# A change to a kernel

A Trainium2 kernel in raw Bass. Each change is traced through the code before it is run; then its result is given, and at the end why.

## The inputs

From the reference program:

~~~python
kernel_name = 'mk_macaron_d2_jaxref_r8_f7df9a'
~~~

The reference program's inputs, by name, type and shape:

~~~text
L0_attn_x: float32 [2, 1024, 256]
L0_attn_ln1_g: float32 [256]
L0_attn_ln1_b: float32 [256]
L0_attn_ln2_g: float32 [256]
L0_attn_ln2_b: float32 [256]
L0_attn_tm_decay: float32 [256]
L0_attn_tm_first: float32 [256]
L0_attn_tm_mk: float32 [1, 1, 256]
L0_attn_tm_mv: float32 [1, 1, 256]
L0_attn_tm_mr: float32 [1, 1, 256]
L0_attn_Wk: float32 [256, 256]
L0_attn_Wv: float32 [256, 256]
L0_attn_Wr: float32 [256, 256]
L0_attn_Wo: float32 [256, 256]
L0_attn_cm_mk: float32 [1, 1, 256]
L0_attn_cm_mr: float32 [1, 1, 256]
L0_attn_Wkey: float32 [1024, 256]
L0_attn_Wval: float32 [256, 1024]
L0_attn_Wcr: float32 [256, 256]
L0_ffn_gate_w: float32 [256, 8]
L0_ffn_w_gate: float32 [8, 256, 176]
L0_ffn_w_up: float32 [8, 256, 176]
L0_ffn_w_down: float32 [8, 176, 256]
L0_ffn_sw_gate: float32 [256, 352]
L0_ffn_sw_up: float32 [256, 352]
L0_ffn_sw_down: float32 [352, 256]
L1_attn_W_in: float32 [768, 256]
L1_attn_b_in: float32 [768]
L1_attn_W_out: float32 [256, 256]
L1_attn_b_out: float32 [256]
L1_ffn_gate_w: float32 [256, 32]
L1_ffn_wg: float32 [32, 256, 96]
L1_ffn_wu: float32 [32, 256, 96]
L1_ffn_wd: float32 [32, 96, 256]
L1_ffn_sg: float32 [256, 192]
L1_ffn_su: float32 [256, 192]
L1_ffn_sd: float32 [192, 256]
~~~

## The kernel

This version passes the check below. Parts that the changes do not touch are left out, as marked.

~~~python
import math
from contextlib import ExitStack
import concourse.bass as bass
from concourse import mybir
F32 = mybir.dt.float32
F32R = mybir.dt.float32r
I32 = mybir.dt.int32
ACT = mybir.ActivationFunctionType
ALU = mybir.AluOpType
AX = mybir.AxisListType
P = 128
D = 256
# ... lines 13 to 16 left out
NB = NTOK // BT
# ... lines 18 to 28 left out
class Layer:
    def __init__(self, experts, top, width, parts):
        self.E, self.K, self.H, self.parts = experts, top, width, parts
# ... lines 32 to 34 left out
        self.TILES = (NTOK * top + experts * (P - 1)) // P
        self.PAIRS = -(-self.TILES // 2)
        self.ROWS = 2 * self.PAIRS * P
        self.NG = NT * top
        self.early = [min(self.PAIRS, (top * (t + 1) + experts) // 2) for t in range(TT)]
    def tiles_in(self, i):
        return min(2, self.TILES - 2 * i)
LY = [Layer(8, 2, 176, 2), Layer(32, 6, 96, 1)]
LAYER = [LY[0], LY[0], LY[1], LY[1]]
PAIR0 = [0, LY[0].PAIRS, 2 * LY[0].PAIRS, 2 * LY[0].PAIRS + LY[1].PAIRS]
GATHER0 = [0, NB * LY[0].NG, 2 * NB * LY[0].NG, 2 * NB * LY[0].NG + NB * LY[1].NG]
# ... lines 46 to 89 left out
def program(nc, x_in, w0s, w0e, wsq, wa0, w1, wsh1, win, wout, gate0, gate1, vecs, rope, bcol, brow, ident_in, tri_in, cvec_in, xd, yd, out):
# ... lines 91 to 107 left out
    with ExitStack() as ctx:
# ... lines 109 to 253 left out
        YB, A_BANK, B_BANK = 0, 4, 6
# ... lines 255 to 298 left out
        scattered = [sem(f"scattered{f}") for f in range(4)]
# ... lines 300 to 406 left out
        def _(sp):
# ... lines 408 to 428 left out
            def tiles(f, between=None):
# ... lines 430 to 436 left out
                sp.wait_ge(scattered[f], 16 * NB * ly.NG)
# ... lines 438 to 487 left out
        def _(pool):
# ... lines 489 to 506 left out
            def scatter_tile(f, t):
# ... lines 508 to 514 left out
                for k in range(ly.K):
                    nc.gpsimd.indirect_dma_start(xd[f // 2][:, :], bass.IndirectOffsetOnAxis(ap=slot_of[:, t, k:k + 1], axis=0),
                                                 xnt[:, t, :], None).then_inc(scattered[f], 16)
# ... lines 518 to 1463 left out
        def _(dve):
# ... lines 1465 to 1635 left out
            def experts(f, bank):
                dve.wait_ge(RT.erow, f + 1)
                if f == 3:
                    copy(emap2[0:1, 0:2 * LAYER[f].PAIRS], ps[0:1, bank, P:P + 2 * LAYER[f].PAIRS])
                copy(emap[0:1, 0:2 * LAYER[f].PAIRS], ps[0:1, bank, 0:2 * LAYER[f].PAIRS]).then_inc(RT.emap, 1)
# ... lines 1641 to 1652 left out
                for i in range(2):
                    st.do(nc.vector.tensor_reduce(wt[:, tiles_of(b), k + i], eq[i][:, :, 0:E], AX.X, ALU.add))
                st.sync()
                if k + 2 == K:
                    stt(wt[:, tiles_of(b), 0:K], wt[:, tiles_of(b), 0:K], 0.5, tot[:, 1, tiles_of(b)].unsqueeze(2).broadcast_to([P, NT, K]),
                        ALU.mult, ALU.mult).then_inc(RT.wt, 1)
            def prod(ch):
                if ch.kind == "c":
                    return
                dve.wait_ge(CK.silu, ch.i + 1)
                rows = S_of[ch.kind][0:ch.H, ch.i % 2, :]
                tt(rows, rows, ps[0:ch.H, ch.bank + 1, :], ALU.mult).then_inc(CK.prod, 1)
            def low_hidden(ch):
                dve.wait_ge(CK.hi, ch.i + 1)
                hl = HL_of[ch.kind]
                tt(hl[0:ch.H, 1, ch.i % 2, :], S_of[ch.kind][0:ch.H, ch.i % 2, :], hl[0:ch.H, 0, ch.i % 2, :].bitcast(F32), ALU.subtract).then_inc(CK.lo, 1)
            def finish(ch):
                rows = XT[:, tiles_of(ch.b), :].rearrange("p a d -> p (a d)")
                sums = ps[:, YB:YB + 2, :].rearrange("p a n -> p (a n)")
                dve.wait_ge(CK.down, ch.i + 1)
                if ch.kind == "c":
                    gate = SR[:, ch.b % 2].rearrange("p a d -> p (a d)")
                    dve.wait_ge(A0.sr, ch.b + 1)
                    dve.wait_ge(A0.xx, ch.b + 1)
                    st.do(stt(gate, gate, 1.0, sums, ALU.add, ALU.mult))
                    st.sync()
                    stt(rows, gate, 0.5, rows, ALU.mult, ALU.add).then_inc(CK.sum, 1)
                else:
                    stt(rows, sums, 0.5, rows, ALU.mult, ALU.add).then_inc(CK.sum, 1)
            def shared(f, b):
                chunks = RUN["s", f, b][0]
                for i, ch in enumerate(chunks):
                    prod(ch)
                    if i:
                        low_hidden(chunks[i - 1])
                low_hidden(chunks[-1])
                finish(chunks[-1])
            def gathered(f, m):
                t, k, n = gather_of(f, m)
                if m % LAYER[f].NG == 0:
                    dve.wait_ge(RT.wt, NB * f + t // NT + 1)
                    dve.wait_ge(CK.sum, GROUP["s", f, t // NT] + 1)
                dve.wait_ge(g_landed[n % G_RING], 16 * (n // G_RING + 1))
                if k > 0:
                    dve.wait_ge(g_used, n)
                stt(XT[:, t, :], G[:, n % G_RING, :], wt[:, t, k:k + 1], XT[:, t, :], ALU.mult, ALU.add).then_inc(g_used, 1)
            def gathered_all(f, first=0, end=None):
                for m in range(first, NB * LAYER[f].NG if end is None else end):
                    gathered(f, m)
            def tiles(f, per_pair, after, beside=None, ahead=None, between=None):
                ly = LAYER[f]
                q0, q1 = PAIR0[f], PAIR0[f] + ly.PAIRS
                lag = 1 if f < 2 else 2
                done = [0]
                def gated(q):
                    dve.wait_ge(TL.silu, q + 1)
                    m = ly.tiles_in(q - q0)
                    bank = up_bank(f, q)
                    if f < 2:
                        src = ps[:, bank:bank + m, ly.H:2 * ly.H]
                    else:
                        src = ps[:, bank, 0:2 * m * ly.H].rearrange("p (a u h) -> p a u h", a=m, u=2)[:, :, 1, :]
                    tt(hid[:, q % 2, 0:m, 0:ly.H], hid[:, q % 2, 0:m, 0:ly.H], src, ALU.mult).then_inc(TL.hid, 1)
                def rows(q):
                    dve.wait_ge(TL.down, q + 1)
                    if q >= Y_RING:
                        dve.wait_ge(TL.sent[q % Y_RING], 16 * (q // Y_RING))
                    m = ly.tiles_in(q - q0)
                    copy(yo[:, q % Y_RING, 0:m].rearrange("p a d -> p (a d)"), ps[:, down_bank(f, q), 0:m * D]).then_inc(TL.y, 1)
                def h_low3(q):
                    dve.wait_ge(TL.hT, q + 1)
                    if q >= 2:
                        dve.wait_ge(TL.down, q - 1)
                    n = ly.tiles_in(q - q0) * P
                    part = lambda v: hTp[0:ly.part, q % 2, v].rearrange("p a t -> p (a t)")[:, 0:n]
                    tt(part(1), ps[0:ly.part, 2, 0:n], part(0).bitcast(F32), ALU.subtract).then_inc(TL.hlo, 1)
                for q in range(q0, q1):
                    if ahead:
                        ahead(q - q0)
                    gated(q)
                    if between:
                        between(q - q0)
                    if f == 3:
                        if q > q0:
                            h_low3(q - 1)
                    elif q >= q0 + lag:
                        rows(q - lag)
                    if f < 2 and q - q0 < NB:
                        weights(f, q - q0)
                    rounds = ly.K // 2
                    if f >= 2 and 2 <= q - q0 < 2 + NB * rounds:
                        n = q - q0 - 2
                        weight_pair(f, n // rounds, 2 * (n % rounds))
                    for _ in range(per_pair):
                        m = done[0]
                        if m < NB * ly.NG and q - q0 >= ly.early[m // ly.K] + after:
                            gathered(f, m)
                            done[0] += 1
                    if beside:
                        beside(q - q0)
                if f == 3:
                    h_low3(q1 - 1)
                else:
                    for q in range(q1 - lag, q1):
                        rows(q)
                return done[0]
            def first_prepare():
                chunks = [ch for b in range(NB) for ch in RUN["s", 0, b][0]]
                def first_stats(b):
                    dve.wait_ge(x_landed[b], 16)
                    stats(F_NORM[0], b, XT[:, tiles_of(b), :])
                def split_low(b):
                    dve.wait_ge(x_split, b + 1)
                    dve.wait_ge(RT.logits, b + 1)
                    tt(XH[0, b][:, 1], XP[b][:, :, :], XH[0, b][:, 0].bitcast(F32), ALU.subtract).then_inc(F_NORM[0].lo, 1)
                def chunk(k):
                    prod(chunks[k])
                    low_hidden(chunks[k - 1])
                    if k >= 2 and chunks[k - 2].last:
                        finish(chunks[k - 2])
                first_stats(0)
                offsets(F_NORM[0], 0)
                first_stats(1)
                offsets(F_NORM[0], 1)
                first_stats(2)
                zed(0, 0, A_BANK)
                offsets(F_NORM[0], 2)
                chosen(0, 0)
                first_stats(3)
                zed(0, 1, A_BANK)
                split_low(0)
                slots(0, 0, A_BANK + 1)
                offsets(F_NORM[0], 3)
                chosen(0, 1)
                zed(0, 2, A_BANK)
                prod(chunks[0])
                slots(0, 1, A_BANK + 1)
                low_hidden(chunks[0])
                split_low(1)
                chosen(0, 2)
                zed(0, 3, A_BANK)
                prod(chunks[1])
                slots(0, 2, A_BANK + 1)
                chunk(2)
                chosen(0, 3)
                chunk(3)
                slots(0, 3, A_BANK + 1)
                for k in range(4, len(chunks)):
                    chunk(k)
                    if k == 4:
                        split_low(2)
                    if k == 7:
                        split_low(3)
                        experts(0, A_BANK)
                low_hidden(chunks[-1])
                for ch in chunks[-2:]:
                    if ch.last:
                        finish(ch)
            def route_stats(b):
                dve.wait_ge(g_used, GATHER0[1] + (b + 1) * LY[0].NG)
                stats(F_NORM[2], b, XT[:, tiles_of(b), :])
            def route_slots(b):
                slots(2, b, ROUTE)
            def route_low(b):
                dve.wait_ge(x_split, NB + b + 1)
                tt(XH[2, b][:, 1], X2[b][:, :, :], XH[2, b][:, 0].bitcast(F32), ALU.subtract).then_inc(F_NORM[2].lo, 1)
# ... lines 1819 to 1829 left out
            def prepare2(first):
                NG = LY[0].NG
                assert first == 3 * NG
# ... lines 1833 to 1836 left out
                gathered_all(1, first + 4, 4 * NG - 2)
                route_slots(2)
                gathered_all(1, 4 * NG - 2)
# ... lines 1840 to 1855 left out
                experts(2, A_BANK)
# ... lines 1857 to 1888 left out
            def lead_in(i):
                if i == 11:
                    dve.wait_ge(g_used, GATHER0[0] + LY[0].NG)
# ... lines 1892 to 1897 left out
                if i == 17:
                    dve.wait_ge(g_used, GATHER0[0] + 2 * LY[0].NG)
# ... lines 1900 to 1912 left out
            def mixing():
# ... lines 1914 to 1995 left out
                experts(1, A_BANK)
# ... lines 1997 to 2038 left out
                tt(XH[3, b][:, 1], ps[:, B_BANK:B_BANK + 2, :], XH[3, b][:, 0].bitcast(F32), ALU.subtract).then_inc(F_NORM[3].lo, 1)
            def normed(b):
                stats(AT_NORM, b, XT[:, tiles_of(b), :])
                offsets(AT_NORM, b, b >= 2)
            def first_turns(i):
                NG = LY[1].NG
                if i in (35, 47, 59):
                    b = (i - 35) // 12
                    dve.wait_ge(g_used, GATHER0[2] + (b + 1) * NG)
                    stats(AT_NORM, b, XT[:, tiles_of(b), :])
                if i in (39, 51, 63):
                    offsets(AT_NORM, (i - 39) // 12)
                if i == 53:
                    dve.wait_ge(att_in, 16 * 6)
                    residual(0)
                if i == 57:
                    residual(1)
            def down_low(g):
                dve.wait_ge(ew_hi, PARTS0 + g + 1)
                if g == 0:
                    dve.wait_ge(TL.down, PAIR0[3])
                rows = lambda v: v[:, 8 * g:8 * g + 8, :]
                tt(rows(WDL), rows(WDR), rows(WDH).bitcast(F32), ALU.subtract).then_inc(ew_lo, 1)
            def window(first):
                f = 3
                NG = LY[1].NG
                m = [first]
                def gathers(n):
                    for _ in range(n):
                        gathered(2, m[0])
                        m[0] += 1
                rotated(0, "k1", KB[:, 0, 0, :], A1.krot)
                gathers(4)
                rotated(0, "q1", QT[:, 0, 0, :], A1.qrot)
                key_sums(0)
                gathers(4)
                rotated(1, "k1", KB[:, 1, 0, :], A1.krot)
                gathers(4 * NG - m[0])
                rotated(1, "q1", QT[:, 1, 0, :], A1.qrot)
                key_sums(1)
                weighted()
                dve.wait_ge(g_used, GATHER0[2] + 4 * NG)
                stats(AT_NORM, 3, XT[:, tiles_of(3), :])
                offsets(AT_NORM, 3, True)
                added(0, 0)
                added(0, 1)
                dve.wait_ge(A1.add, 2)
                stats(F_NORM[f], 0, XT[:, tiles_of(0), :])
                offsets(F_NORM[f], 0, True)
                added(0, 2)
                added(0, 3)
                dve.wait_ge(A1.add, 4)
                stats(F_NORM[f], 1, XT[:, tiles_of(1), :])
                offsets(F_NORM[f], 1, True)
                rotated(2, "k1", KB[:, 0, 0, :], A1.krot)
                split_low(0)
                chosen(f, 0)
                rotated(2, "q1", QT[:, 0, 0, :], A1.qrot)
                slots(f, 0, A_BANK)
                split_low(1)
                key_sums(2)
                chosen(f, 1)
                residual(2)
                slots(f, 1, A_BANK)
                rotated(3, "k1", KB[:, 1, 0, :], A1.krot)
                residual(3)
                rotated(3, "q1", QT[:, 1, 0, :], A1.qrot)
                key_sums(3)
                weighted()
                for h in range(ST // 2):
                    added(1, h)
                    if h % 2:
                        b = 2 + h // 2
                        dve.wait_ge(A1.add, 5 + h)
                        stats(F_NORM[f], b, XT[:, tiles_of(b), :])
                offsets(F_NORM[f], 2, True)
                offsets(F_NORM[f], 3, True)
                for b in (2, 3):
                    split_low(b)
                    chosen(f, b)
# ... lines 2119 to 2126 stand in the diff
            nc.vector.memset(idle[:, :], 0.0)
            nc.vector.memset(sc[:, :, 8:16], -1.0)
            nc.vector.memset(sc[:, :, 32:40], -1.0)
            nc.vector.memset(half_page[:, :].bitcast(F32), 63.5 / P)
            nc.vector.memset(one[:, :].bitcast(F32), 1.0)
            dve.wait_ge(raw_in, 48)
            raw0 = rest[:, 0, 0:KD * 8].rearrange("p (k e) -> p k e", k=KD)
            raw1 = val[:, 0:2, :]
            st.do(copy(graw[0][:, :, :], raw0))
            st.do(copy(graw[1][:, :, :], raw1))
            st.sync()
            for l in range(2):
                st.do(copy(gsplit[l][:, 0], graw[l][:, :, :]))
            st.sync()
            for l in range(2):
                st.do(tt(gsplit[l][:, 1], graw[l][:, :, :], gsplit[l][:, 0].bitcast(F32), ALU.subtract))
            copy(tri[:, :], val[:, 2:6, :].rearrange("p a e -> p (a e)")).then_inc(consts_ready, 1)
            dve.wait_ge(consts_in, 48)
            first_prepare()
            lead_out(tiles(0, 2, 3, lead_in))
            dve.wait_ge(g_used, GATHER0[1])
            mixing()
            m = tiles(1, 2, 3, route_beside, route_ahead, route_between)
            prepare2(m)
            m = tiles(2, 2, 5, first_turns)
            window(m)
            m = tiles(3, 2, 5)
            gathered_all(3, m)
def by_k(w):
    return w.reshape(KD, P, -1).transpose(1, 0, 2).reshape(P, -1)
def padded(w, axis, n):
    import numpy as np
    widths = [(0, 0)] * w.ndim
    widths[axis] = (0, n - w.shape[axis])
    return np.pad(w, widths)
def expert_table(gate, up, down, ly):
    import numpy as np
    E, H = ly.E, ly.H
    gu = np.concatenate([gate, up], axis=2).reshape(E, KD, P, 2 * H).transpose(0, 2, 1, 3).reshape(E, P, KD * 2 * H)
    d = padded(down.reshape(E, ly.parts, ly.part, D).transpose(0, 2, 1, 3).reshape(E, ly.part, ly.parts * D), 1, P)
    return np.concatenate([gu, d], axis=2)
def kernel(**inputs):
    import numpy as np
    import concourse.bacc as bacc
    from concourse.bass_utils import run_bass_kernel_spmd
    a = {k: np.asarray(v) for k, v in inputs.items()}
    g = lambda n: a["L0_attn_" + n]
    f0 = lambda n: a["L0_ffn_" + n]
    f1 = lambda n: a["L1_ffn_" + n]
    n = SH0 * P
    sg, su, sd = padded(f0("sw_gate"), 1, n), padded(f0("sw_up"), 1, n), padded(f0("sw_down"), 0, n)
    cut = lambda c: slice(c * P, (c + 1) * P)
    w0s = np.ascontiguousarray(np.stack([np.concatenate([by_k(sg[:, cut(c)]), by_k(su[:, cut(c)]), sd[cut(c)]], axis=1) for c in range(SH0)]))
    w0e = np.ascontiguousarray(expert_table(f0("w_gate"), f0("w_up"), f0("w_down"), LY[0]).transpose(1, 0, 2))
    routed = expert_table(f1("wg"), f1("wu"), f1("wd"), LY[1])
    E1, EW1 = LY[1].E, LY[1].EW
    w1 = np.ascontiguousarray(routed.reshape(E1 // 4, 4, P, EW1).transpose(0, 2, 1, 3).reshape(E1 // 4, P, 4 * EW1))
    half = lambda w, c: by_k(w[:, c * H1:(c + 1) * H1])
    wsh1 = np.ascontiguousarray(np.stack([
        np.concatenate([half(f1("sg"), c), half(f1("su"), c), padded(f1("sd")[c * H1:(c + 1) * H1], 0, P)], axis=1) for c in range(SH1)]))
    wsq = np.ascontiguousarray(np.concatenate([by_k(g(n).T) for n in ("Wk", "Wv", "Wr", "Wo", "Wcr")], axis=1))
    wa0 = np.ascontiguousarray(np.stack([np.concatenate([by_k(g("Wkey").T[:, cut(j)]), g("Wval").T[cut(j)]], axis=1) for j in range(HID)]))
    pair = np.arange(P) ^ 1
    first, second = np.arange(P), P + np.arange(P)
    sel = np.concatenate([D + first, D + pair, D + second, first, pair, second, 2 * D + first, 2 * D + second])
    win = np.ascontiguousarray(a["L1_attn_W_in"][sel].T.reshape(KD, P, 4 * D).transpose(1, 0, 2))
    wout = np.ascontiguousarray(a["L1_attn_W_out"].T.reshape(KD, P, D).transpose(1, 0, 2))
    bcol = np.ascontiguousarray(a["L1_attn_b_in"][sel].reshape(8, P).T)
    brow = np.ascontiguousarray(np.broadcast_to(a["L1_attn_b_out"], (P, D)))
    flat = lambda v: v.reshape(-1, P).T
    vecs = np.ascontiguousarray(np.concatenate([flat(g(n)) for n in VEC], axis=1))
    half = D // 2
    inv = (np.float32(1.0) / np.float32(10000.0) ** (np.arange(0, half, 2, dtype=np.float32) / np.float32(half))).astype(np.float32)
    freq = np.repeat(np.arange(SEQ, dtype=np.float32)[:, None] * inv[None, :], 2, axis=1)
    sign = np.where(np.arange(P) % 2 == 0, -1.0, 1.0).astype(np.float32)[None, :]
    tables = np.stack([np.cos(freq), np.sin(freq) * sign]).astype(np.float32)
    rope = np.ascontiguousarray(tables.transpose(0, 2, 1))
    cvec = np.ascontiguousarray(np.stack([np.arange(P), np.ones(P)], axis=1).astype(np.float32))
    gate = lambda w: np.ascontiguousarray(by_k(w))
    arrays = {
        "x_in": np.ascontiguousarray(a["L0_attn_x"].reshape(NTOK, D)), "w0s": w0s, "w0e": w0e, "wsq": wsq, "wa0": wa0, "w1": w1, "wsh1": wsh1,
# ... lines 2208 to 2218 left out
~~~

## The check

Each version is built for the chip and then run in the instruction-level simulator with its race detector on. The run must end, and the outputs must be finite and agree with the reference within bounds. A version can fail by a data race, a semaphore race, a deadlock, NaN or inf, wrong values, a read of memory that it has not written, or a refusal by the build. The simulator fills memory that was never written with NaN and refuses most reads of bytes that still belong to an earlier tile. The race detector takes semaphore waits and drains, with what follows from them, as order. Queue order serves between TensorE's matmuls and transposes, except in the row-tile case below; on another engine it does not order a compute instruction's write after an earlier compute instruction's read, whatever the distance. It also counts as data races, when nothing orders them, two engines on one PSUM bank and 32-partition quadrant, reads included; two matmuls from different row tiles of one tiling mode into one bank and quadrant; and two Pool instructions in which different Q7 cores both read or both write the same 16 partitions, the cores being counted from each operand's start partition. A wait on an engine's compute instruction covers its earlier compute instructions. Most reads of SBUF or PSUM bytes last written under another tensor's name are refused, padding included.

## Change 1, to the kernel above

~~~diff
--- before.py
+++ after.py
@@ -2119,8 +2119,9 @@
                     slots(f, b, A_BANK)
                 for b in range(NB):
                     shared(f, b)
-                    if b == NB - 1:
-                        experts(f, A_BANK)
+                experts(f, A_BANK)
+                dve.wait_ge(scattered[f], 16 * (NB * NG - 1))
+                for b in range(NB):
                     down_low(b)
             nc.vector.memset(minus_half[:, :], -0.5)
             nc.vector.memset(zeros[:, :], 0.0)
~~~

### Trace

1. The single hunk sits at the tail of `window`, f = 3.
   - (a) `experts(f, A_BANK)` leaves the `b == NB - 1` branch and follows the loop. It touches `ps` bank 4, `emap2`, `emap`, `RT.erow` and `RT.emap`.
   - (b) A new line appears: `dve.wait_ge(scattered[f], 16 * (NB * NG - 1))`.
   - (c) `down_low(0..3)` moves behind all four `shared(3, b)`. It touches `WDL`, `WDR`, `WDH`, `ew_hi`, `TL.down` and `ew_lo`.

2. Sizes. `sums` spans two 512-wide banks, 1024 values, against `XT[:, tiles_of(b), :]` at D = 256, so NT = 4. `LY[1]` has top 6, so NG = 24. `prepare2` asserts `first == 3 * NG` and runs to `4 * NG`, and `down_low` covers 8 of 32 experts per g, so NB = 4. NB * NG = 96, and the new threshold is 16 * 95 = 1520. `NG` is assigned in `window`, and `scattered` is a list of four, so `scattered[3]` exists.

3. (a) The DVE order was shared 0, low 0, shared 1, low 1, shared 2, low 2, shared 3, experts, low 3. It becomes shared 0 to 3, experts, wait, low 0 to 3. Does `experts` still come after its data? It opens with `dve.wait_ge(RT.erow, f + 1)`, i.e. 4, which is unchanged, and it still follows `shared(3, 3)`. Its neighbours write other buffers. `RT.emap` still gets its single increment here. That question is closed by the `RT.erow` wait.

4. (c) `down_low(g)` waits for `ew_hi >= PARTS0 + g + 1`; g = 0 also waits for `TL.down >= PAIR0[3]`. The trips run g = 0, 1, 2, 3 with rows 0:8, 8:16, 16:24 and 24:32. Delaying them preserves both waits, and `TL.down` at g = 0 precedes the later trips in queue order as before. The increments of `ew_lo` keep their order and number. No new operand or slot is used.

5. Could the delay close a cycle? `shared(3, b)` waits on `CK.silu`, `CK.hi` and `CK.down`. A cycle needs another engine to wait on `ew_lo` before it supplies one of those or `RT.erow`, or before it issues the scatters. Those engine bodies are left out, so nothing printed shows such a wait. The names place the low down-weights in the tile phase, which is `tiles(3, 2, 5)`, after `window`.

6. (b) Is 1520 reachable? `scatter_tile` runs `for k in range(ly.K)`, each DMA ending `.then_inc(scattered[f], 16)`. That gives 16 tiles of 6, 96 DMAs and a total of 1536. SP waits for exactly that: `sp.wait_ge(scattered[f], 16 * NB * ly.NG)`. The slots for all four blocks are issued on DVE earlier in `window`, so the scatters do not need DVE to get past the new line for that input. On the printed lines the wait is not a deadlock.

7. Which increments meet 1520? For the last tile, t = 15, Pool issues k = 0 to 5 back to back in the printed loop, with no wait between iterations. When these six are issued the preceding 90 account for at most 1440. The wait needs 80 more out of 96. That may come from k = 0 to 4, or from k = 1 to 5 with k = 0 outstanding, or from a mixture of partial counts.

8. Does the shared queue order the completions? The Trainium skill's DMA page states that two DMAs through the same engine are not ordered in completion and that nothing orders DMAs across the 16 engines. It also says that two DMAs in flight on one semaphore let early completions of the later one fill the count meant for the earlier, and asks for one semaphore per slot in flight. So queue order on Pool does not select which 95 are meant.

9. SP's use escapes this because 1536 is the full total, which only every increment together can reach. The gather ring escapes it with one `g_landed[n % G_RING]` per slot. The new wait, one DMA short of the total, has neither property. The final 16 units are not ordered with it: the sixth DMA may increment before or after DVE passes.

10. Does a stale read result? `down_low` reads `WDR` and `WDH`, not `xd`, and SP still waits for 1536 before the gated tile loads. Values stay right, and no memory race follows from the threshold.

11. Weighing: the moves in (a) and (c) keep their waits and data. The new wait can be met by different sets of increments from DMAs in flight together, which holds on every schedule given the unbroken k loop. An unseen cycle through `ew_lo` is only a remote possibility. The forecast is a semaphore race on `scattered[3]`.

Verdict before the run: it fails with a semaphore race (chance of passing: 14 in 100).

### Result

The version failed with a semaphore race.

~~~text
SemaphoreRace: DVE (I-23128) waits for semaphore $126 scattered3 >= 1520, which can be met by Pool (I-2329) (incremented it to 16), Pool (I-2332) (incremented it to 32), Pool (I-2335) (incremented it to 48), Pool (I-2338) (incremented it to 64), Pool (I-2341) (incremented it to 80), Pool (I-2344) (incremented it to 96), Pool (I-2347) (incremented it to 112), Pool (I-2350) (incremented it to 128), Pool (I-2353) (incremented it to 144), Pool (I-2356) (incremented it to 160), Pool (I-2359) (incremented it to 176), Pool (I-2362) (incremented it to 192), Pool (I-2365) (incremented it to 208), Pool (I-2368) (incremented it to 224), Pool (I-2371) (incremented it to 240), Pool (I-2374) (incremented it to 256), Pool (I-2377) (incremented it to 272), Pool (I-2380) (incremented it to 288), Pool (I-2383) (incremented it to 304), Pool (I-2386) (incremented it to 320), Pool (I-2389) (incremented it to
~~~

## Trying a fix

Steps 7 to 9 found this fault: DVE I-23128 waits for scattered3 >= 1520, one increment below the total of 1536, and the message, cut in its list, names Pool increments from 16 upward. The repair tried here counts all 96 DMAs.

~~~diff
--- before.py
+++ after.py
@@ -2121,5 +2121,5 @@
                     shared(f, b)
                 experts(f, A_BANK)
-                dve.wait_ge(scattered[f], 16 * (NB * NG - 1))
+                dve.wait_ge(scattered[f], 16 * NB * NG)
                 for b in range(NB):
                     down_low(b)
~~~

At 1536 every increment of the 96 scatters is needed, so none is left unordered with the wait, and the threshold matches the one that SP already uses. The moved `experts` and `down_low` calls stay. The remaining risk is a deadlock that the race hid: a left-out engine body may need `ew_lo` before the last scatter or before the shared chunks. The slots are issued earlier, so this is unlikely. Chance of passing: 88 in 100.

The patched version passed the check.

The run confirms that the wait at the full total of 1536 clears the race and that this order does not hang in the simulator; the patched version was not run on a chip. The patch cures the fault and keeps both moves. It gives up a start of `down_low(0)` while 16 of the 1536 units are outstanding. On the printed lines the wait guards no data that `down_low` reads, even at 1536. The forecast's deadlock risk through `ew_lo` was a guess at left-out bodies. No other printed wait needs mending.

## Why change 1 failed

The check's ban on semaphore races decides. When a wait counts increments of DMAs in flight, as here, an increment that it leaves uncounted is safe only if it is ordered after the wait or after the increments that the wait counted; the 16 units left uncounted here have neither order. No DVE line printed before the change waits on `scattered[3]`, and SP waits for the full total. Only the checker objects: `down_low` reads weight buffers, not `xd`. No run on a chip is shown.

The trace in hindsight. The forecast was right. Steps 6 to 8 decided it; steps 6 and 8 hold. Step 7 is right that different sets of increments can meet the wait, but it is narrower than the message: it takes the first 90 DMAs as complete ("The wait needs 80 more out of 96"), whereas no printed line makes them complete before the last six are issued, and the message's list starts at the first increment. Step 5 left a doubt about `ew_lo` because the other engine bodies are left out. The patched version keeps all four `down_low` calls where the change put them and passes, so that order closes no cycle in the simulator.

To carry over. When a change adds a wait on a semaphore that several DMAs in flight increment, compare the threshold with the total of all increments that are not ordered after the wait. Below that total, different sets of increments can meet it, unless the uncounted increments are ordered after the counted ones, as by a wait between the DMAs.
